# A change to a kernel

A Trainium2 kernel in raw Bass. Each change is traced through the code before it is run; then its result is given, and at the end why.

## The inputs

From the reference program:

~~~python
kernel_name = 'mk_seq_preln_d1_jaxref_r4_938cf9'
~~~

The reference program's inputs, by name, type and shape:

~~~text
L0_attn_hidden_states: float32 [8, 512, 512]
L0_attn_wq_a: float32 [384, 512]
L0_attn_q_norm_w: float32 [384]
L0_attn_wq_b: float32 [3072, 384]
L0_attn_wkv_a: float32 [192, 512]
L0_attn_kv_norm_w: float32 [128]
L0_attn_wkv_b: float32 [4096, 128]
L0_attn_wo: float32 [512, 2048]
L0_ffn_gate_w: float32 [512, 1536]
L0_ffn_up_w: float32 [512, 1536]
L0_ffn_down_w: float32 [1536, 512]
L0_ffn_gate_scale: float32 [1536]
L0_ffn_up_scale: float32 [1536]
L0_ffn_down_scale: float32 [512]
~~~

## The kernel

This version passes the check below. Parts that the changes do not touch are left out, as marked.

~~~python
from contextlib import ExitStack
import concourse.bass as bass
import numpy as np
from concourse import mybir
F32 = mybir.dt.float32
F16 = mybir.dt.float16
F8 = mybir.dt.float8e4
I32 = mybir.dt.int32
U16 = mybir.dt.uint16
ALU = mybir.AluOpType
ACT = mybir.ActivationFunctionType
AX_X = mybir.AxisListType.X
P = 128
B, S, H = 8, 512, 512
NH = 16
QL, KL = 384, 128
DN, DR, DV = 128, 64, 128
DQK = DN + DR
FF = 1536
NT = S // P
NK = H // P
# ... lines 22 to 24 left out
EPS_LN = 1e-5
EPS_RMS = 1e-6
XS = 2.0**6
# ... lines 28 to 37 left out
PROJ = 1.0 / (XS * WS)
# ... lines 39 to 54 left out
B_PLAIN = 2
N_DUO = NH // 2 - 1
HB = H // 2
# ... lines 58 to 70 left out
RSQRT_OPS = 9
RMS_N = RSQRT_OPS
def build(nc, x, w_a, w_pe, w_nope, w_k, w_v, w_o, norm_cols, kv_norm_row, w_ffn,
          gate_scale, up_scale, down_scale, ident_d, cos_d, sin_d, out):
    ctx = ExitStack()
    with ctx:
        def sb(name, shape, dt):
            return ctx.enter_context(nc.sbuf_tensor(name, shape, dt))
        def sem(name):
            return ctx.enter_context(nc.semaphore(name))
        WA = sb("WA", [P, 2, NK, QL + KL + DR], F16)
        WAB = sb("WAB", [P, 2, NH, QL], F16)
        WPE = sb("WPE", [P, 2, NQ, NH * DR], F16)
        WVO = sb("WVO", [P, NH, 2, H], F16)
        WFF = sb("WFF", [P, 3 * NK * FF], F16)
        W3 = WFF[:, :].rearrange("p (c w k f) -> p c w k f", c=NF, w=3, k=NK)
        WG, WU, WD = W3[:, :, 0], W3[:, :, 1], WFF[:, :].rearrange("p (c w d) -> p c w d", c=NF, w=3)[:, :, 2]
        ident = sb("ident", [P, P], F32)
        cosT = sb("cosT", [P, NT, HR], F32)
        sinT = sb("sinT", [P, NT, HR], F32)
        gsc = sb("gsc", [P, NF], F32)
        usc = sb("usc", [P, NF], F32)
        ncol = sb("ncol", [P, NQ + 1], F32)
        bn = sb("bn", [P, NT, 6], F32)
        mv = sb("mv", [P, NT, 2], F32)
        ss = sb("ss", [P, NT, 2], F32)
        rs_v = sb("rs_v", [P, 8], F32)
        rs_y = sb("rs_y", [P, 8], F32)
        rs_t = sb("rs_t", [P, 8], F32)
        rs_u = sb("rs_u", [P, 8], F32)
        rs_x = sb("rs_x", [P, NT], F32)
        rs_s = sb("rs_s", [P, NT, 2], F32)
        mx = sb("mx", [P, NT], F32)
        shift = sb("shift", [P, NT], F32)
        esum = sb("esum", [P, 2, NT], F32)
        dsum = sb("dsum", [P, NT], F32)
        rden = sb("rden", [P, NT], F32)
# ... lines 108 to 113 stand in the diff
            size = {F32: 4, F16: 2, F8: 1, U16: 2}[dt]
            n = int(np.prod(shape))
            assert at % 4 == 0 and n * size % 4 == 0 and at + n * size <= ARENA_B, (at, shape)
            v = arena[:, at // 4:(at + n * size) // 4]
            if dt is not F32:
                v = v.bitcast(dt)
            if len(shape) == 1:
                return v
            names = "abcde"[:len(shape)]
            return v.rearrange(f"p ({' '.join(names)}) -> p {' '.join(names)}",
                               **{c: s for c, s in zip(names, shape)})
        at = [0]
        def take(nbytes):
            a = at[0]
            at[0] += nbytes
# ... lines 129 to 133 left out
        XN2 = carve(o_pbuf, F32, NT, H)
        TH = carve(o_pbuf, F32, 2, S)
        GT = carve(o_pbuf + 4096, F32, 2, S)
        YT = carve(o_pbuf, F32, NT, H)
        FT = carve(o_pbuf + 8192, F32, 2, S)
        FU = carve(o_pbuf + 12288, F16, 4, 2, S)
        DSC = carve(o_pbuf + 20480, F32, H)
# ... lines 141 to 176 left out
        XHL = carve(o_pbuf + 8192, F16, 2, NT, H)
        XR = carve(o_xr, F32, NT, H)
        XN = carve(o_xn, F32, NT, H)
        XT1 = carve(o_xn, F16, 2, NT, NK, P)
        STG = carve(o_xt, F16, 2, NT, H)
        STG_FIRST = WFF[:, 3 * NK * FF - 2 * NT * H:].rearrange("p (a t h) -> p a t h", a=2, t=NT)
        assert at[0] <= ARENA_B, at[0]
# ... lines 184 to 189 left out
        assert 8 * n_blk == 2 * N_DUO * 2 * H
        T32 = carve(o_misc, F32, 4, HB)
        XE = carve(o_misc, F32, 2, HB)
        dsum_duo = sb("dsum_duo", [P, 2, NT], F32)
        rden_duo = sb("rden_duo", [P, 2, NT], F32)
# ... lines 195 to 200 left out
        o_gk = (3 * NK * FF - 2 * NT * H) // 2
        g_k = wff32[:, o_gk:o_gk + NH * KL].rearrange("p (h n) -> p h n", h=NH)
        g_kn = carve(o_qpe + 1024 + 4 * NH * KL, F32, KL)
        o_gv = (3 * NK * FF - 2 * NT * H) // 2 - NH * KL
# ... lines 205 to 234 left out
        TURN_STEPS = {7: (0, 0), 9: (1, 0), 11: (0, 1), 12: (1, 1)}
        def by_pool(b, i, t):
            return (b - B_PLAIN) * (2 * N_DUO + N_TWO) + (2 * i + t - 1 if i < N_TWO else i + N_TWO + 1)
        def by_act(b, i, t):
            return (b - B_PLAIN) * (6 * N_DUO - N_TWO) + (2 * i if i < N_TWO else 3 * i - N_TWO) + t + 1
        def halves_landed(b, i):
            return (b * (NH // 2) + i // 2) * 32
        def half_cols(half):
            return slice(2 * half * P, 2 * half * P + 2 * P)
        def any_bank(n):
            return SC[:, n, :] if n < 4 else bank[n - 4][:, :]
        s = {n: sem(n) for n in (
            "ld_id", "ld_const", "ld_ncol", "ld_a", "ld_pe", "ld_k", "ld_v", "ld_x", "ld_res", "ld_dsc",
# ... lines 248 to 254 stand in the diff
            "sp", "ex", "ph", "pl", "den", "rden", "ctp", "cth", "ctl", "outp", "outr",
            "gu", "th", "gt", "ft", "fh", "fl", "dn", "yt", "yo", "yv",
            "sq", "t_plain", "t_sum", "t_hi", "t_lo", "t_out", "dsn", "rdn", "nm", "nm3", "x_hi", "x_sum", "x_lo", "w_early", "w_late",
        )}
        f_ld = [sem(f"f_ld{i}") for i in range(2)]
        qt_t = [sem(f"qt_t{half}") for half in range(2)]
        q1_t = [sem(f"q1_t{i}") for i in range(2)]
        x_t = [[sem(f"x_t{p}{half}") for half in range(2)] for p in range(2)]
        p_t = [[sem(f"p_t{i}{h}") for h in range(2)] for i in range(2)]
        ld_x0 = [sem(f"ld_x0{t}") for t in range(NT)]
        ld_nope = [sem(f"ld_nope{q}") for q in range(4)]
        ld_o = [sem(f"ld_o{q}") for q in range(4)]
        class Chain:
            def __init__(self, eng, name, base):
                self.eng, self.sem, self.base, self.n = eng, s[name], base, 0
            def add(self, ins):
                self.n += 1
                ins.then_inc(self.sem, 1)
            def wait(self):
                self.eng.wait_ge(self.sem, self.base + self.n)
            def link(self, ins):
                self.add(ins)
                self.wait()
        def tile(t):
            return slice(t * P, (t + 1) * P)
# ... lines 280 to 325 left out
        def _(sp):
# ... lines 327 to 353 left out
            def prob_rows_hi(g, par, half):
                two = slice(2 * half, 2 * half + 2)
                sp.wait_ge(s["ph"], NT * g + 2 * half + 2)
                sp.sem_inc(s["turn"])
                sp.dma_start_transpose(PT[:, par, 0, two].rearrange("p t k q -> p (t k) q"),
                                       PH[:, par, two, :].rearrange("p t k -> p (t k)")).then_inc(p_t[par][half], 16)
            def prob_rows_lo(g, par, half):
                two = slice(2 * half, 2 * half + 2)
                sp.wait_ge(s["pl"], 2 * g + half + 1)
                sp.sem_inc(s["turn"])
                sp.dma_start_transpose(PT[:, par, 1, two].rearrange("p t k q -> p (t k) q"),
                                       PL[:, par, two, :].rearrange("p t k -> p (t k)")).then_inc(p_t[par][half], 16)
# ... lines 366 to 401 left out
            def next_input(b):
                sp.wait_ge(s["qkv"], (b + 1) * 2 * NT)
# ... lines 404 to 406 left out
                for half in range(2):
                    two = slice(2 * half, 2 * half + 2)
                    sp.dma_start(XN[:, two], xb[bass.ds(b + 1, 1), :, two].rearrange("a p t d -> (a p) t d")).then_inc(
                        s["ld_x"], 16)
            def turn_input(b, p, stg):
                sp.wait_ge(s["xs"], (b + 1) * 2 * NT)
                for half in range(2):
                    two = slice(2 * half, 2 * half + 2)
                    sp.sem_inc(s["turn"])
                    sp.dma_start_transpose(XT1[:, p, two].rearrange("p t k q -> p (t k) q"),
                                           stg[:, p, two, :].rearrange("p t h -> p (t h)")).then_inc(s["xt1"], 16)
            def turn_input_part(b, p, half):
                two = slice(2 * half, 2 * half + 2)
                sp.wait_ge(s["xs"], b * 2 * NT + 4 + 2 * p + 4 * half - 2 * p * half)
                sp.sem_inc(s["turn"])
                sp.dma_start_transpose(XT1[:, p, two].rearrange("p t k q -> p (t k) q"),
                                       STG[:, p, two, :].rearrange("p t h -> p (t h)")).then_inc(s["xt1"], 16)
            def turn_rows(b, half):
                two = slice(2 * half, 2 * half + 2)
                for p, made in enumerate(("xth", "xtl")):
                    sp.wait_ge(s[made], (b + 1) * NT + 2 * half + 2)
                    sp.sem_inc(s["turn"])
                    sp.dma_start_transpose(XTT[:, p, two].rearrange("p t k q -> p (t k) q"),
                                           XHL[:, p, two, :].rearrange("p t h -> p (t h)")).then_inc(x_t[p][half], 16)
            def query_rows(a, half):
                two = slice(2 * half, 2 * half + 2)
                for p, made in enumerate(("qsh", "qsl")):
                    sp.wait_ge(s[made], a * NT + 2 * half + 2)
                    sp.sem_inc(s["turn"])
                    sp.dma_start_transpose(QT[:, p, two].rearrange("p t k q -> p (t k) q"),
                                           query_halves(a)[:, p, two, :].rearrange("p t n -> p (t n)")).then_inc(qt_t[half], 16)
# ... lines 438 to 467 left out
            def batch(b, last, first=False, plain=False, ahead=True):
                base = b * NH
                stg = STG_FIRST if first else STG
                for i in range(NH):
# ... lines 472 to 489 left out
                    if i == (0 if plain else 1) and not first:
                        sp.wait_ge(s["stored"], b * (16 * NT))
                        sp.dma_start(XR, xb[bass.ds(b, 1)].rearrange("a p t d -> (a p) t d")).then_inc(s["ld_res"], 16)
# ... lines 493 to 506 left out
                sp.dma_start(DSC, down_scale.rearrange("(a d) -> a d", a=1).broadcast_to((P, H))).then_inc(s["ld_dsc"], 16)
# ... lines 508 to 510 left out
                if first:
                    sp.wait_ge(s["qkv"], 2 * 2 * NT)
# ... lines 513 to 533 left out
                for t in range(NT):
# ... lines 535 to 538 left out
                    sp.dma_start(ob[bass.ds(b, 1), :, t].rearrange("a p d -> (a p) d"), XR[:, t]).then_inc(s["stored"], 16)
# ... lines 540 to 550 left out
            sp.dma_start(XR, x[0].rearrange("(t p) d -> p t d", p=P)).then_inc(s["ld_res"], 16)
# ... lines 552 to 566 left out
        def _(pe):
# ... lines 568 to 595 left out
            def x_transposes(u, t, src):
                pe.wait_ge(s["xn"], u * NT + t + 1)
                for k in range(NK):
                    m = pe.transpose(SC[:, t, tile(k)], src[:, t, tile(k)], ident[:])
                m.then_inc(s["xtp"], 1)
            def latent(which, t, setup=False, a=None):
                xt = (lambda p, k: XT[:, p, k, tile(t)]) if setup else (lambda p, k: XT1[:, p, t, k, :])
                c0, c1 = (0, QL) if which == "q" else (QL, NA)
                dst = latent_banks(setup, a)[which][t][:, 0:c1 - c0]
                for k in range(NK):
                    m = mul3(pe, dst, lambda p: xt(p, k), lambda p: WA[:, p, k, c0:c1], k == 0, k == NK - 1)
                m.then_inc(s["qkv"], 1)
            def first_latent():
                dst = latent_banks(True)["q"][0][:, 0:QL]
                pe.wait_ge(s["w_hi"], N_A)
                pe.wait_ge(s["xth"], 1)
                for p, q in ((0, 0), (0, 1), (1, 0)):
                    if q == 1:
                        pe.wait_ge(s["w_lo"], N_A)
                    if p == 1:
                        pe.wait_ge(s["xtl"], 1)
# ... lines 617 to 619 left out
                m.then_inc(s["qkv"], 1)
            def setup_latents():
                first_latent()
                for t in range(1, NT):
                    pe.wait_ge(s["xth"], t + 1)
                    pe.wait_ge(s["xtl"], t + 1)
# ... lines 626 to 713 left out
            def values_by_halves(b, par, dsts, ready=(), halves=range(2)):
                for half in halves:
# ... lines 716 to 718 left out
                    cols, two = slice(2 * half * P, 2 * half * P + 2 * P), slice(2 * half, 2 * half + 2)
# ... lines 720 to 853 left out
            def attention(b, last, first):
# ... lines 855 to 896 left out
                pe.wait_ge(s["xt1"], (b + 1) * 64)
# ... lines 898 to 941 left out
            def ffn(b, last, first):
# ... lines 943 to 1030 left out
                elif first:
                    for t in range(NT):
                        if t == 2:
                            pe.wait_ge(s["outr"], (b + 1) * (NH * NT))
                            latent("k", 3, a=b + 1)
                        pe.wait_ge(s["lat"], (b + 1) * (2 * NT) + (2, 3, 5, 6)[t])
                        x_transposes(u, t, XN2)
# ... lines 1038 to 1041 left out
                for c in range(1, NF):
# ... lines 1043 to 1048 left out
                    elif c >= 2 and not (last and c == NF - 1):
# ... lines 1050 to 1077 left out
        def _(act):
            def absorbed_hi(m):
                act.wait_ge(s["ab_psum"], m + 1)
                _, _, src, dst, scale = ab_step(m)
                act.activation(dst(0), by_head(src), ACT.Copy, scale=scale).then_inc(s["w_hi"], 1)
            def absorbed_copy(m):
# ... lines 1084 to 1087 left out
                act.activation(WST[:, m % 4, :], src, ACT.Copy, scale=scale).then_inc(s["ab_cp"], 1)
            def absorbed_first_halves(m):
                act.wait_ge(s["ab_cp"], m - N_AB_FIRST + 1)
                act.activation(ab_step(m)[3](0), by_head(WST[:, m % 4, :]), ACT.Copy).then_inc(s["ab_hi"], 1)
            def absorbed_both(m):
                act.wait_ge(s["ab_psum"], m + 1)
                _, _, src, dst, scale = ab_step(m)
                act.activation(dst(0), by_head(src), ACT.Copy, scale=scale).then_inc(s["ab_hi"], 1)
                absorbed_copy(m)
            def output_hi(h):
                act.wait_ge(s["vo_psum"], h + 1)
                src, dst, scale = vo_step(h)
                act.activation(dst(0), src, ACT.Copy, scale=scale).then_inc(s["w_hi"], 1)
            def round_half(c):
# ... lines 1102 to 1107 left out
                act.activation(f_b8[q], f_ring[q], ACT.Copy, scale=0.5, saturate=False).then_inc(s["f_b"], 1)
            def round_rest(c):
                k, q = c % 2, f_set(c)
                act.wait_ge(s["f_a"], c + 1)
                act.activation(WFF[:, c * FC:(c + 1) * FC], f_a8[q], ACT.Copy).then_inc(s["f_aw"], 1)
                act.wait_ge(s["f_b"], c + 1)
                if c >= 2:
                    act.wait_ge(s["f_free"], c - 1)
                act.activation(f_b16[k], f_b8[q], ACT.Copy, scale=2.0).then_inc(s["f_bw"], 1)
            def x_hi(u, tiles=range(NT)):
                for t in tiles:
                    act.wait_ge(s["xtp"], (u if u < 2 else 2) * NT + t + 1)
                    act.activation(XT[:, 0, :, tile(t)], SC[:, t, :].rearrange("p (k n) -> p k n", k=NK), ACT.Copy,
                                   scale=XS).then_inc(s["xth"], 1)
# ... lines 1122 to 1129 stand in the diff
                src = latent_banks(setup, a)[which][t]
                act.wait_ge(s["qkv"], a * (2 * NT) + (i + 1))
                if not (setup and i == 0):
                    act.wait_ge(s["ssq"], a * (2 * NT) + i)
                col = 0 if which == "q" else 1
                act.activation(JUNK[:, 0:n], src[:, 0:n], ACT.Square, scale=float(PROJ / np.sqrt(n)),
                               accum_out=ss[:, t, col:col + 1]).then_inc(s["ssq"], 1)
                act.activation(raw, src[:, 0:QL if which == "q" else KL + DR], ACT.Copy).then_inc(s["lat"], 1)
            def kv_hi(a):
                if isinstance(a, int) and a == 0:
                    act.wait_ge(s["set_chain"], 2 * RMS_N)
                for t in range(NT):
                    m = act.activation(KV[:, 0, t, :], KN[:, t, :], ACT.Copy, scale=rs_s[:, t, 1:2])
                m.then_inc(s["kvh"], 1)
            def queries_hi(a, t):
                if isinstance(a, int) and a == 0:
                    act.wait_ge(s["set_chain"], RMS_N)
                elif t == 0:
                    act.wait_ge(s["rms_chain"], a * RMS_N)
                act.activation(query_halves(a)[:, 0, t, :], QN[:, t, :], ACT.Copy, scale=rs_s[:, t, 0:1]).then_inc(s["qsh"], 1)
            def kpe_hi(a):
                act.wait_ge(s["kr"], a + 1)
                for half in range(2):
                    act.activation(KPN[:, :, half * DR:(half + 1) * DR], KR, ACT.Copy).then_inc(s["kph"], 1)
            def rot_hi(a, n):
                half, t = n // NT, n % NT
                act.wait_ge(s["rot"], a * 2 * N_ROT + 2 * n + 2)
                act.activation(QPE[:, half * 8:half * 8 + 8, t, DR * (t % 2):DR * (t % 2) + DR],
                               rot_buf(a, n).rearrange("p (h d) -> p h d", h=NH // 2), ACT.Copy).then_inc(s["qpeh"], 1)
# ... lines 1159 to 1185 left out
            def qa_hi(g, par):
                act.wait_ge(s["qap"], g + 1)
                act.activation(QA[:, par, 0, :], BQ[:, :], ACT.Copy, scale=QDOWN).then_inc(s["qah"], 1)
            def probs(g, par, first, landed=None, context_of=None):
                for t in range(NT):
                    if t == NT - 1 and context_of is not None:
                        context_hi(*context_of)
                    act.wait_ge(s["shift"], NT * g + t + 1)
                    if not first and t % 2 == 0:
                        act.wait_ge(s["pl"], 2 * g - 1 + t // 2)
                    if landed is not None and t % 2 == 0:
                        act.wait_ge(p_t[par][t // 2], landed)
                    act.activation(P32[:, t, :], SC[:, t, :], ACT.Exp, scale=EXP_SCALE, bias=shift[:, t:t + 1],
                                   accum_out=esum[:, par, t:t + 1]).then_inc(s["ex"], 1)
                    act.activation(PH[:, par, t, :], SC[:, t, :], ACT.Exp, scale=EXP_SCALE,
                                   bias=shift[:, t:t + 1]).then_inc(s["ph"], 1)
            def probs_divided(b, i):
                g, par, n = b * NH + i, i % 2, (b - B_PLAIN) * (2 * N_DUO) + i
                for t in range(NT):
                    act.wait_ge(s["shift"], NT * g + t + 1)
                    if i > 1 and t % 2 == 0:
                        act.wait_ge(s["pl"], 2 * (b * NH + exps_free(i)) + 1 + t // 2)
                    act.activation(exps(i)[:, t, :], SC[:, t, :], ACT.Exp, scale=EXP_SCALE, bias=shift[:, t:t + 1],
# ... lines 1209 to 1211 left out
                for t in range(NT):
# ... lines 1213 to 1217 left out
                    if t == NT - 1 or t == NT - 2 and i < N_TWO:
                        act.wait_ge(s["nm3"], by_pool(b, i, t))
                        act.activation(PH[:, par, t, :], exps(i)[:, t, :], ACT.Copy).then_inc(s["ph"], 1)
                    else:
                        act.activation(PH[:, par, t, :], exps(i)[:, t, :], ACT.Copy,
# ... lines 1223 to 1236 left out
            def sum_hi(j):
# ... lines 1238 to 1240 left out
                act.activation(WVO[:, 2 * j].rearrange("p a n -> p (a n)"), T32.rearrange("p m n -> p (m n)"),
                               ACT.Copy).then_inc(s["t_hi"], 1)
            def context_hi(b, i):
                j = i // 2
                act.wait_ge(s["cth"], b * N_CT + i + 1)
                if i % 2 == 0:
                    act.wait_ge(s["outp"], b * (NH * NT) + max(0, 8 * j - 8))
                    act.activation(XP[j % 2][:, 0, X_E1], BC[:, 0:HB], ACT.Copy, scale=1.0 / NS).then_inc(s["x_hi"], 1)
# ... lines 1249 to 1252 left out
            def context_half_hi(b, half, banks=VBANK_END[1], n0=NH):
# ... lines 1254 to 1257 left out
                act.activation(CT[:, 0, cols], banks[half][:, cols], ACT.Copy, scale=CS).then_inc(s["cth"], 1)
            def squares(b, t, made):
# ... lines 1260 to 1262 left out
                act.activation(XN2[:, t, :], XR[:, t, :], ACT.Square, scale=-float(H), bias=row_sum[:, t:t + 1],
                               accum_out=row_sq[:, t:t + 1]).then_inc(s["sq"], 1)
            def next_rows_hi(b, t):
                act.wait_ge(s["x32"], b * NT + t + 1)
# ... lines 1267 to 1269 left out
                else:
                    act.wait_ge(s["xs"], b * 2 * NT + 2 * t)
                act.activation(STG[:, 0, t, :], XN[:, t, :], ACT.Copy).then_inc(s["xs"], 1)
            def attention(b, last, first, plain):
# ... lines 1274 to 1288 left out
                elif plain:
# ... lines 1290 to 1302 left out
                elif plain:
# ... lines 1304 to 1315 left out
                for k in range(2):
# ... lines 1317 to 1329 left out
                    if not last:
                        latent(b + 1, k)
# ... lines 1332 to 1334 left out
                elif plain:
# ... lines 1336 to 1347 left out
                latent(b + 1, 2)
                if not plain:
                    context_half_hi(b, 0, VBANK_LATE, NH - 1)
                    context_half_hi(b, 1, VBANK_LATE, NH - 1)
                for t in range(NT):
                    squares(b, t, (b * NH + NH - 1) * NT + t + 1)
                if first:
                    for i in range(3, 2 * NT - 2):
                        latent(b + 1, i)
                    x_hi(b + 1, (0, 1))
                    latent(b + 1, 2 * NT - 2)
                    x_hi(b + 1, (2, 3))
                    latent(b + 1, 2 * NT - 1)
                    return
                latent(b + 1, 3)
# ... lines 1363 to 1371 stand in the diff
                def tanh(c):
                    par = c % 2
                    act.wait_ge(s["gu"], 2 * (b * NF + c) + 1)
                    act.activation(TH[:, par, :], GBANK(c)[:, :], ACT.Tanh, scale=gsc[:, c:c + 1]).then_inc(s["th"], 1)
                def fused_hi(c):
                    act.wait_ge(s["ft"], b * NF + c + 1)
                    if c >= 4:
                        act.wait_ge(s["dn"], b * (NF - 1 + NT) + c - 3)
                    act.activation(FU[:, c % 4, 0, :], FT[:, c % 2, :], ACT.Copy).then_inc(s["fh"], 1)
                def small_work(c):
                    if c in (2, 3):
                        queries_hi(b + 1, 2 * c - 4)
                        queries_hi(b + 1, 2 * c - 3)
                    if c == 4:
                        kv_hi(b + 1)
                for c in range(NF):
# ... lines 1388 to 1395 left out
                    if chunk is not None:
# ... lines 1397 to 1407 left out
                    if chunk is not None:
# ... lines 1409 to 1416 left out
            for k in range(N_A):
                act.activation(WA[:, 0, k, :], g_a[:, k, :], ACT.Copy, scale=WS).then_inc(s["w_hi"], 1)
            x_hi(0)
            def rope_weights_hi(j):
                act.activation(WPE[:, 0, j, :], g_pe[:, j, :], ACT.Copy,
                               scale=ncol[:, j:j + 1]).then_inc(s["w_hi"], 1)
            for i in range(3):
                latent(0, i, True)
# ... lines 1425 to 1427 left out
            for i in range(3, 6):
                latent(0, i, True)
            queries_hi(0, 0)
            queries_hi(0, 1)
            latent(0, 6, True)
            queries_hi(0, 2)
            queries_hi(0, 3)
            latent(0, 7, True)
# ... lines 1436 to 1445 left out
        def _(dve):
            def split_lo(dst, src, scale, hi):
                return dve.scalar_tensor_tensor(out=dst, in0=src, scalar=scale, in1=hi, op0=ALU.mult, op1=ALU.subtract)
            def weights_lo(n, src, dst, scale):
                dve.wait_ge(s["w_hi"], n + 1)
                split_lo(dst(1), src, scale, dst(0)).then_inc(s["w_lo"], 1)
            def round_chunk(c):
                k, q = c % 2, f_set(c)
                dve.wait_ge(f_ld[k], 16 * (c // 2) + 16)
                if c >= 2:
                    dve.wait_ge(s["f_aw"], c - 1)
                dve.tensor_scalar(f_a8[q], f_ring[q], 240.0, -240.0, ALU.min, ALU.max,
                                  saturate=False).then_inc(s["f_a"], 1)
            def clip_chunk(c):
                k = c % 2
                dve.wait_ge(s["f_bw"], c + 1)
                if c >= 1:
                    dve.wait_ge(s["f_free"], c)
                dve.tensor_scalar(f_clip, f_b16[k], 240.0, -240.0, ALU.min, ALU.max).then_inc(s["f_clip"], 1)
            def join_chunk(c):
# ... lines 1466 to 1480 stand in the diff
                    elif k == 0:
                        link(dve.tensor_scalar(as_v(ve), v, eps, None, ALU.add))
                    elif k == 1:
                        link(dve.tensor_scalar(y.bitcast(I32), ve.bitcast(I32), -0.5, float(RSQRT_MAGIC), ALU.mult,
                                                  ALU.add))
                    elif k in (2, 6):
                        link(dve.tensor_tensor(t, y, y, ALU.mult))
                    elif k == 3:
                        link(dve.scalar_tensor_tensor(out=t, in0=t, scalar=third, in1=ve, op0=ALU.mult, op1=ALU.mult))
                    elif k == 4:
                        link(dve.scalar_tensor_tensor(out=u, in0=t, scalar=-1.25 * scale / third, in1=t, op0=ALU.add,
                                                         op1=ALU.mult))
                    elif k == 5:
                        link(dve.scalar_tensor_tensor(out=y, in0=u, scalar=1.875 * scale, in1=y, op0=ALU.add,
                                                         op1=ALU.mult))
                    elif k == 7:
                        link(dve.scalar_tensor_tensor(out=t, in0=t, scalar=-0.5 / scale ** 2, in1=ve, op0=ALU.mult,
                                                         op1=ALU.mult))
                    else:
                        link(dve.scalar_tensor_tensor(out=y if out is None else out, in0=as_v(t) if out is not None else t,
                                                         scalar=1.5, in1=as_v(y) if out is not None else y, op0=ALU.add,
                                                         op1=ALU.mult))
            LN_N = 9 + RSQRT_OPS
            LN2_N = 1 + RSQRT_OPS
            LN3_N = 1 + 2 * RSQRT_OPS
# ... lines 1506 to 1508 left out
            def setup_stats():
                ch = Chain(dve, "ln_chain", 0)
                for t in range(NT):
                    dve.wait_ge(ld_x0[t], 16)
                    ch.add(dve.bn_stats(bn[:, t, :], XN[:, t, :]))
                ch.wait()
                ch.add(dve.memset(rs_t[:, 0:NT], 0.0))
                for t in range(NT):
                    ch.add(dve.bn_aggr(mv[:, t, :], bn[:, t, :]))
                ch.wait()
                rsqrt(ch, mv[:, :, 1], NT, EPS_LN)
                assert ch.n == LN_N
            def layer_norm(dst, src, tiles=range(NT)):
                for t in tiles:
                    dve.tensor_scalar(dst[:, t, :], src[:, t, :], mv[:, t, 0:1], rs_y[:, t:t + 1], ALU.subtract,
                                      ALU.mult).then_inc(s["xn"], 1)
            def x_lo(u, tiles=range(NT)):
                for t in tiles:
                    dve.wait_ge(s["xth"], u * NT + t + 1)
                    split_lo(XT[:, 1, :, tile(t)], SC[:, t, :].rearrange("p (k n) -> p k n", k=NK), XS,
# ... lines 1529 to 1535 stand in the diff
                ch = Chain(dve, "ln1_chain", b * LN1_N + done)
                if part < 2:
                    dve.wait_ge(s["ld_x"], b * 32 + 32)
                    for k in (2 * part, 2 * part + 1):
                        ch.add(dve.bn_stats(bn[:, k, :], XN[:, k, :]))
                    ch.wait()
                elif part == 2:
                    ch.add(dve.memset(rs_t[:, 0:NT], 0.0))
                    for k in range(NT):
                        ch.add(dve.bn_aggr(mv[:, k, :], bn[:, k, :]))
                    ch.wait()
                else:
                    rsqrt(ch, mv[:, :, 1], NT, EPS_LN, range(0, 6) if part == 3 else range(6, RSQRT_OPS), out=rs_x[:],
                          scale=XS)
                assert done + ch.n == (2, 4, 9, 15, LN1_N)[part]
            def next_rows(b, t):
                if t == 0:
                    dve.wait_ge(s["ln1_chain"], (b + 1) * LN1_N)
                dve.tensor_scalar(XN[:, t, :], XN[:, t, :], mv[:, t, 0:1], rs_x[:, t:t + 1], ALU.subtract,
                                  ALU.mult).then_inc(s["x32"], 1)
            def latents_norm(a, part):
                first, end = ((0, 3), (3, 6), (6, RSQRT_OPS))[part]
                if first == 0:
                    dve.wait_ge(s["ssq"], (a + 1) * 2 * NT)
                ch = Chain(dve, "rms_chain", (a - 1) * RMS_N + first)
                rsqrt(ch, ss[:, :, :], 2 * NT, EPS_RMS, range(first, end), out=rs_s[:, :, :], scale=QS * PROJ)
                if end == RSQRT_OPS:
                    assert first + ch.n == RMS_N
                    dve.wait_ge(s["lat"], (a + 1) * 2 * NT)
            def setup_roots(col, first=0, end=RSQRT_OPS):
                if first == 0:
                    dve.wait_ge(s["ssq"], (col + 1) * NT)
                ch = Chain(dve, "set_chain", col * RMS_N + first)
                rsqrt(ch, ss[:, :, col], NT, EPS_RMS, range(first, end), at=col * NT, out=rs_s[:, :, col],
                      scale=QS * PROJ)
                if end == RSQRT_OPS:
                    dve.wait_ge(s["lat"], (col + 1) * NT)
            def keys_lo(a):
                dve.wait_ge(s["kvh"], a + 1)
                for t in range(NT):
                    m = split_lo(KV[:, 1, t, :], KN[:, t, :], rs_s[:, t, 1:2], KV[:, 0, t, :])
                m.then_inc(s["kvl"], 1)
            def queries_lo(a, t):
                dve.wait_ge(s["qsh"], a * NT + t + 1)
                split_lo(query_halves(a)[:, 1, t, :], QN[:, t, :], rs_s[:, t, 0:1], query_halves(a)[:, 0, t, :]).then_inc(s["qsl"], 1)
            def rot_products(a, n, src):
# ... lines 1582 to 1585 left out
                pair = src.rearrange("p (h d two) -> p h d two", d=HR, two=2)
                for m, tab in enumerate((cosT, sinT)):
                    r = dve.tensor_tensor(
                        TRG[:, n % 2, m].rearrange("p (h d two) -> p h d two", d=HR, two=2), pair,
                        tab[:, t, :].unsqueeze(1).unsqueeze(3).broadcast_to((P, NH // 2, HR, 2)), ALU.mult)
                r.then_inc(s["rot4"], 1)
            def rot_lo(a, n):
                half, t = n // NT, n % NT
                heads = slice(half * 8, half * 8 + 8)
                dve.wait_ge(s["qpeh"], a * N_ROT + n + 1)
                hi, lo = (slice(DR * o, DR * o + DR) for o in (t % 2, 1 - t % 2))
                dve.tensor_tensor(QPE[:, heads, t, lo], rot_buf(a, n).rearrange("p (h d) -> p h d", h=NH // 2),
                                  QPE[:, heads, t, hi], ALU.subtract).then_inc(s["qpel"], 1)
# ... lines 1599 to 1630 left out
            def qa_lo(g, par):
                dve.wait_ge(s["qah"], g + 1)
                split_lo(QA[:, par, 1, :], BQ[:, :], QDOWN, QA[:, par, 0, :]).then_inc(s["qal"], 1)
            def maxima(g):
                for t in range(NT):
# ... lines 1636 to 1638 left out
                    dve.tensor_scalar(shift[:, t:t + 1], mx[:, t:t + 1], -EXP_SCALE, LN_BOOST, ALU.mult,
                                      ALU.add).then_inc(s["shift"], 1)
            def sums_of_head(g, par, to=rden):
                dve.wait_ge(s["ex"], NT * g + NT)
                dve.tensor_scalar(dsum[:], esum[:, par, :], KS * VS * CS, None, ALU.mult).then_inc(s["den"], 1)
# ... lines 1644 to 1648 left out
            def context(n, cols, src=BC, hi=True):
                if hi:
                    dve.wait_ge(s["ctp"], n + 1)
                    dve.tensor_scalar(CT[:, 0, cols], src[:, cols], CS, None, ALU.mult).then_inc(s["cth"], 1)
                dve.wait_ge(s["cth"], n + 1)
                split_lo(CT[:, 1, cols], src[:, cols], CS, CT[:, 0, cols]).then_inc(s["ctl"], 1)
            def add_out(g, t, banks=OBANK, by=rden, sums=None):
                done = g * NT if g < B_PLAIN * NH else order_of_head(g // NH, g % NH)
                if t == 0:
                    dve.wait_ge(s["rden"], sums_done(g))
                    if g >= B_PLAIN * NH:
                        dve.wait_ge(s["outr"], done)
                dve.wait_ge(s["outp"], done + t + 1)
                dve.scalar_tensor_tensor(out=XR[:, t, :], in0=banks[t], scalar=by[:, t:t + 1],
                                         in1=XR[:, t, :], op0=ALU.mult, op1=ALU.add, accum_out=sums).then_inc(s["outr"], 1)
            def reciprocals(b, i, halves=range(2)):
                g, par = b * NH + i, i % 2
                for half in halves:
                    two = slice(2 * half, 2 * half + 2)
                    dve.wait_ge(s["ex"], NT * g + 2 * half + 2)
                    for t in (2 * half, 2 * half + 1):
                        dve.tensor_scalar(dsum_duo[:, par, t:t + 1], esum[:, par, t:t + 1], 1.0 / NS, None,
                                          ALU.mult).then_inc(s["dsn"], 1)
                    dve.wait_ge(s["dsn"], ((b - B_PLAIN) * (2 * N_DUO) + i) * 4 + 2 * half + 2)
                    dve.reciprocal(rden_duo[:, par, two], dsum_duo[:, par, two]).then_inc(s["rdn"], 1)
            def context_rows(b, i):
# ... lines 1675 to 1682 left out
                dve.tensor_scalar(x, BC[:, :].rearrange("p (m n) -> p m n", m=2), 1.0 / NS, None,
                                  ALU.mult).then_inc(s["cth"], 1)
            def context_lo(b, i):
# ... lines 1686 to 1691 left out
                else:
                    split_lo(XP[j % 2][:, 1, X_E1], BC[:, 0:HB], 1.0 / NS, XP[j % 2][:, 0, X_E1]).then_inc(s["ctl"], 1)
# ... lines 1694 to 1703 left out
            def add_to(k, bank):
                _, i, n = ADDS[k]
                to = XR[:, 2 * i:2 * i + 2, n * HB:(n + 1) * HB]
                dve.scalar_tensor_tensor(out=to, in0=bank[:, :].rearrange("p (t n) -> p t n", t=2),
                                         scalar=1.0 / (KS * VS), in1=to, op0=ALU.mult, op1=ALU.add).then_inc(s["outr"], 1)
            def add_last(b, k, done):
                add_late(b, k, 10 if k in (4, 5) else k + 1, done)
            def add_late(b, k, made, done):
                dve.wait_ge(s["outp"], order_of_duo(b, N_DUO - 1) + made)
                dve.wait_ge(s["outr"], order_of_duo(b, N_DUO - 1) + done)
# ... lines 1714 to 1798 left out
            def end_of_attention(b):
                g, u, n = b * NH + NH - 1, b + 1, b * N_CT + NH - 1
                cols = [slice(2 * half * P, 2 * half * P + 2 * P) for half in range(2)]
                ch = Chain(dve, "ln_chain", norms_done(b))
# ... lines 1803 to 1811 left out
                def norm(half):
                    two = (2 * half, 2 * half + 1)
# ... lines 1814 to 1816 left out
                    dve.wait_ge(s["sq"], b * NT + 2 * half + 2)
                    ch.wait()
# ... lines 1819 to 1855 left out
            def last_of_attention(b, first):
# ... lines 1857 to 1870 left out
                if b < B_PLAIN:
                    context(n - 2, slice(0, S))
# ... lines 1873 to 1885 left out
                context(n - 1, slice(0, S), BQ)
# ... lines 1887 to 1893 left out
                half_context = lambda half: context(n + half, slice(2 * half * P, 2 * half * P + 2 * P),
                                                    (VBANK_LAST if b < B_PLAIN else VBANK_LATE)[half], b < B_PLAIN)
                if b >= B_PLAIN:
                    duo_adds(b, N_DUO - 1, (0, 1, 2, 3))
                    half_context(0)
                    for k, done in ((6, 4), (7, 4), (4, 6), (5, 4)):
                        add_late(b, k, 8 if k in (4, 5) else k - 1, done)
# ... lines 1901 to 1903 left out
                    half_context(1)
                ch = Chain(dve, "ln_chain", norms_done(b))
                for t in range(NT):
                    add_out(g, t, OBANK if b < B_PLAIN else OBANK_LATE, sums=row_sum[:, t:t + 1])
                def means():
                    dve.wait_ge(s["outr"], g * NT + NT)
                    ch.add(dve.tensor_scalar(mv[:, :, 0], row_sum[:], 1.0 / H, None, ALU.mult))
                if first:
                    means()
                    dve.wait_ge(s["sq"], NT)
                    ch.wait()
                    rsqrt(ch, row_sq[:], NT, EPS_LN, of=1.0 / H ** 3)
                    assert ch.n == LN2_N
# ... lines 1917 to 1931 stand in the diff
                x_rows_lo(b, 3)
            def ffn(b, last, first):
                def tile_step(c):
                    n, par = b * NF + c, c % 2
                    dve.wait_ge(s["th"], n + 1)
                    dve.scalar_tensor_tensor(out=GT[:, par, :], in0=TH[:, par, :], scalar=1.0, in1=GBANK(c)[:, :],
                                             op0=ALU.add, op1=ALU.mult).then_inc(s["gt"], 1)
                    dve.wait_ge(s["gt"], n + 1)
                    dve.wait_ge(s["gu"], 2 * n + 2)
                    if c >= 2:
                        dve.wait_ge(s["fl"], n - 1)
                    dve.scalar_tensor_tensor(out=FT[:, par, :], in0=UBANK(c)[:, :], scalar=usc[:, c:c + 1],
                                             in1=GT[:, par, :], op0=ALU.mult, op1=ALU.mult).then_inc(s["ft"], 1)
                for c in range(NF):
                    made = ffn_made(c) if first else None
                    chunk = ffn_chunk(c) if first else None
                    if made is not None:
                        clip_chunk(made)
                    if chunk is not None and c != 2:
                        round_chunk(chunk)
                    if made is not None:
                        join_chunk(made)
                    tile_step(c)
                    if chunk is not None and c == 2:
# ... lines 1956 to 1981 left out
                for t in range(NT):
                    dve.wait_ge(s["dn"], b * (NF - 1 + NT) + NF - 1 + t + 1)
                    dve.scalar_tensor_tensor(out=YT[:, t], in0=SC[:, t, :], scalar=1.0 / FS, in1=DSC, op0=ALU.mult,
                                             op1=ALU.mult).then_inc(s["yt"], 1)
                    if last and t >= 2:
                        dve.wait_ge(s["yt"], b * NT + t + 1)
                        dve.tensor_tensor(XR[:, t, :], XR[:, t, :], YT[:, t], ALU.add).then_inc(s["yv"], 1)
# ... lines 1989 to 1998 left out
            layer_norm(XN, XN)
            dve.wait_ge(s["ld_ncol"], 16)
            cc = Chain(dve, "c_cols", 0)
            cc.add(dve.tensor_scalar(ncol[:, 0:NQ], ncol[:, 0:NQ], WS, None, ALU.mult))
            cc.add(dve.tensor_scalar(ncol[:, NQ:NQ + 1], ncol[:, NQ:NQ + 1], VS, None, ALU.mult))
# ... lines 2004 to 2007 left out
            cc.add(dve.scalar_tensor_tensor(out=usc[:], in0=usc[:], scalar=FS / (2 * XS * XS), in1=gsc[:],
                                            op0=ALU.mult, op1=ALU.mult))
            cc.wait()
            cc.link(dve.tensor_scalar(gsc[:], gsc[:], 0.5 / XS, None, ALU.mult))
# ... lines 2012 to 2017 left out
        def _(pool):
            def rotate(a, n):
# ... lines 2020 to 2022 left out
                rq = rot_buf(a, n).rearrange("p (n two) -> p n two", two=2)
# ... lines 2024 to 2026 left out
            def keys_rotate(a):
# ... lines 2028 to 2033 left out
                kc.wait()
# ... lines 2035 to 2037 left out
                kc.wait()
# ... lines 2039 to 2044 left out
            def head(g, par, halves=range(2)):
                for half in halves:
                    two = slice(2 * half, 2 * half + 2)
# ... lines 2048 to 2061 left out
            def next_norm(b, t, stg):
                n = b * 2 * NT + 2 * t
                if t == 0:
                    pool.wait_ge(s["ln1_chain"], (b + 1) * (9 + RSQRT_OPS))
                    pool.sem_inc(s["turn"])
                pool.tensor_scalar(XN[:, t, :], XN[:, t, :], mv[:, t, 0:1], rs_x[:, t:t + 1], ALU.subtract,
                                   ALU.mult).then_inc(s["x32"], 1)
                pool.wait_ge(s["x32"], b * NT + t + 1)
                pool.sem_inc(s["turn"])
                pool.tensor_copy(stg[:, 0, t, :], XN[:, t, :]).then_inc(s["xs"], 1)
                pool.wait_ge(s["xs"], n + 1)
                pool.tensor_tensor(stg[:, 1, t, :], XN[:, t, :], stg[:, 0, t, :], ALU.subtract).then_inc(s["xs"], 1)
            def next_rows_lo(b, t):
                pool.wait_ge(s["x32"], b * NT + t + 1)
                pool.wait_ge(s["xs"], b * 2 * NT + 2 * t + 1)
                pool.tensor_tensor(STG[:, 1, t, :], XN[:, t, :], STG[:, 0, t, :], ALU.subtract).then_inc(s["xs"], 1)
# ... lines 2078 to 2106 left out
            def head_divided(b, i):
# ... lines 2108 to 2110 left out
                for t in (NT - 2, NT - 1) if i < N_TWO else (NT - 1,):
                    pool.tensor_tensor(exps(i)[:, t, :], exps(i)[:, t, :], rden_duo[:, par, t:t + 1].broadcast_to((P, S)),
                                       ALU.mult).then_inc(s["nm3"], 1)
# ... lines 2114 to 2117 left out
                for half in range(2):
                    two = slice(2 * half, 2 * half + 2)
# ... lines 2120 to 2129 left out
            def rotated_halves(a, n):
                half, t = n // NT, n % NT
                heads = slice(half * 8, half * 8 + 8)
                hi, lo = (slice(DR * o, DR * o + DR) for o in (t % 2, 1 - t % 2))
# ... lines 2134 to 2136 left out
                pool.tensor_copy(QPE[:, heads, t, hi], raw).then_inc(s["qpeh"], 1)
                pool.wait_ge(s["qpeh"], a * N_ROT + n + 1)
                pool.tensor_tensor(QPE[:, heads, t, lo], raw, QPE[:, heads, t, hi], ALU.subtract).then_inc(s["qpel"], 1)
# ... lines 2140 to 2202 left out
            def ffn(b, last, first):
# ... lines 2204 to 2216 left out
                for t in range(2 if last else NT):
                    pool.wait_ge(s["yt"], b * NT + t + 1)
                    pool.tensor_tensor(XR[:, t, :], XR[:, t, :], YT[:, t], ALU.add).then_inc(s["yo"], 1)
# ... lines 2220 to 2223 left out
            pool.tensor_tensor(g_k, g_k, g_kn.unsqueeze(1).broadcast_to((P, NH, KL)), ALU.mult).then_inc(s["k_scaled"], 1)
# ... lines 2225 to 2284 left out
~~~

## The check

Each version is built for the chip and then run in the instruction-level simulator with its race detector on. The run must end, and the outputs must be finite and agree with the reference within bounds. A version can fail by a data race, a semaphore race, a deadlock, NaN or inf, wrong values, a read of memory that it has not written, or a refusal by the build. The simulator fills memory that was never written with NaN and refuses most reads of bytes that still belong to an earlier tile. The race detector takes semaphore waits and drains, with what follows from them, as order. Queue order serves between TensorE's matmuls and transposes, except in the row-tile case below; on another engine it does not order a compute instruction's write after an earlier compute instruction's read, whatever the distance. It also counts as data races, when nothing orders them, two engines on one PSUM bank and 32-partition quadrant, reads included; two matmuls from different row tiles of one tiling mode into one bank and quadrant; and two Pool instructions in which different Q7 cores both read or both write the same 16 partitions, the cores being counted from each operand's start partition. A wait on an engine's compute instruction covers its earlier compute instructions. Most reads of SBUF or PSUM bytes last written under another tensor's name are refused, padding included.

## Change 1, to the kernel above

~~~diff
--- before.py
+++ after.py
@@ -108,6 +108,7 @@
         rden_end = sb("rden_end", [P, NT], F32)
         row_sum = sb("row_sum", [P, NT], F32)
         row_sq = sb("row_sq", [P, NT], F32)
+        rs_n = sb("rs_n", [P, NT], F32)
         ARENA_B = 109056
         arena = sb("arena", [P, ARENA_B // 4], F32)
         def carve(at, dt, *shape):
@@ -248,7 +249,7 @@
             "stored", "turn", "c_cols", "k_scaled", "ab_psum", "vo_psum", "w_hi", "w_lo", "ab_cp", "ab_hi", "ab_lo",
             "f_a", "f_aw", "f_b", "f_bw", "f_clip", "f_diff", "f_free",
             "ln_chain", "set_chain", "rms_chain", "k_chain",
-            "ln1_chain", "x32", "xs", "xt1", "xn", "xtp", "xth", "xtl", "qkv", "ssq",
+            "ln1_chain", "x32", "xs", "xt1", "xn", "nb", "xtp", "xth", "xtl", "qkv", "ssq",
             "kvh", "kvl", "qsh", "qsl", "kt_t", "kr", "kph", "kpl",
             "qpp", "rot4", "rot", "qpeh", "qpel",
             "lat", "qap", "qah", "qal", "mxr", "shift",
@@ -1122,8 +1123,9 @@
             def x_rows_hi(b, t):
                 if t == 0:
                     act.wait_ge(s["ctp"], (b + 1) * N_CT)
-                act.wait_ge(s["xn"], (b + 1) * NT + t + 1)
-                act.activation(XHL[:, 0, t, :], XN2[:, t, :], ACT.Copy, scale=XS).then_inc(s["xth"], 1)
+                act.wait_ge(s["nb"], (b - 1) * 2 + t // 2 + 1)
+                act.activation(XHL[:, 0, t, :], XR[:, t, :], ACT.Identity, scale=rs_y[:, t:t + 1],
+                               bias=rs_n[:, t:t + 1]).then_inc(s["xth"], 1)
             def latent(a, i, setup=False):
                 which, t = latents_order(setup)[i]
                 n, raw = (QL, QN[:, t, :]) if which == "q" else (KL, KRAW[:, t, :])
@@ -1363,9 +1365,9 @@
                 x_rows_hi(b, 0)
                 x_rows_hi(b, 1)
                 latent(b + 1, 4)
-                latent(b + 1, 5)
                 x_rows_hi(b, 2)
                 x_rows_hi(b, 3)
+                latent(b + 1, 5)
                 latent(b + 1, 6)
                 latent(b + 1, 7)
             def ffn(b, last, first):
@@ -1466,15 +1468,17 @@
                 k = c % 2
                 dve.wait_ge(s["f_clip"], c + 1)
                 dve.tensor_tensor(f_clip, f_b16[k], f_clip, ALU.subtract).then_inc(s["f_diff"], 1)
-            def rsqrt(ch, v, n, eps, ops=range(RSQRT_OPS), at=0, out=None, scale=1.0, of=None, within=None):
+            def rsqrt(ch, v, n, eps, ops=range(RSQRT_OPS), at=0, out=None, scale=1.0, of=None, within=None, alone=True):
                 ve, y, t, u = rs_v[:, at:at + n], rs_y[:, at:at + n], rs_t[:, at:at + n], rs_u[:, at:at + n]
                 as_v = (lambda a: a.rearrange("p (a b) -> p a b", a=v.shape[1])) if len(v.shape) == 3 else lambda a: a
                 third = float(np.sqrt(0.375 * scale))
                 def link(ins):
                     ch.add(ins)
+                    done = ch.n
                     if within is not None and k in within:
                         within[k]()
-                    ch.wait()
+                    if alone:
+                        dve.wait_ge(ch.sem, ch.base + done)
                 for k in ops:
                     if k == 0 and of is not None:
                         link(dve.tensor_scalar(as_v(ve), v, of, eps, ALU.mult, ALU.add))
@@ -1529,7 +1533,7 @@
                              XT[:, 0, :, tile(t)]).then_inc(s["xtl"], 1)
             def x_rows_lo(b, t):
                 dve.wait_ge(s["xth"], (b + 1) * NT + t + 1)
-                split_lo(XHL[:, 1, t, :], XN2[:, t, :], XS, XHL[:, 0, t, :]).then_inc(s["xtl"], 1)
+                split_lo(XHL[:, 1, t, :], XN2[:, t, :], 1.0, XHL[:, 0, t, :]).then_inc(s["xtl"], 1)
             LN1_N = 9 + RSQRT_OPS
             def next_norm(b, part):
                 done = (0, 2, 4, 9, 15)[part]
@@ -1917,15 +1921,27 @@
                     layer_norm(XN2, XR)
                     x_lo(u)
                     return
-                lo, hi = row_sq[:, 0:2], row_sq[:, 2:4]
+                front, rear = row_sq[:, 0:2], row_sq[:, 2:4]
+                def rear_step(k, alone=False, within=None):
+                    if k == 0:
+                        dve.wait_ge(s["sq"], b * NT + NT)
+                    rsqrt(ch, rear, 2, EPS_LN, range(k, k + 1), at=2, scale=XS, of=1.0 / H ** 3, alone=alone,
+                          within=None if within is None else {k: within})
+                def shift(two):
+                    dve.scalar_tensor_tensor(out=rs_n[:, two], in0=mv[:, two, 0], scalar=-1.0, in1=rs_y[:, two],
+                                             op0=ALU.mult, op1=ALU.mult).then_inc(s["nb"], 1)
                 dve.wait_ge(s["sq"], b * NT + 2)
-                rsqrt(ch, lo, 2, EPS_LN, range(0, 1), of=1.0 / H ** 3)
-                means()
-                rsqrt(ch, lo, 2, EPS_LN, range(1, RSQRT_OPS), of=1.0 / H ** 3)
-                layer_norm(XN2, XR, (0, 1))
-                dve.wait_ge(s["sq"], b * NT + NT)
-                rsqrt(ch, hi, 2, EPS_LN, at=2, of=1.0 / H ** 3,
-                      within={1: lambda: x_rows_lo(b, 0), 3: lambda: x_rows_lo(b, 1)})
+                rsqrt(ch, front, 2, EPS_LN, scale=XS, of=1.0 / H ** 3,
+                      within={0: means, 6: lambda: rear_step(0), 7: lambda: rear_step(1), 8: lambda: rear_step(2)})
+                shift(slice(0, 2))
+                ch.wait()
+                rear_step(3, True, lambda: layer_norm(XN2, XR, (0,)))
+                rear_step(4, True, lambda: layer_norm(XN2, XR, (1,)))
+                rear_step(5, True)
+                rear_step(6, True, lambda: x_rows_lo(b, 0))
+                rear_step(7, True, lambda: x_rows_lo(b, 1))
+                rear_step(8, True)
+                shift(slice(2, 4))
                 assert ch.n == LN3_N
                 layer_norm(XN2, XR, (2, 3))
                 x_rows_lo(b, 2)
~~~

### Trace

1. The diff, in order.
 - New tile `rs_n` [P, NT] F32, 16 bytes per partition.
 - New semaphore `nb`.
 - `x_rows_hi` waits `nb` instead of `xn`, and reads `XR`, `rs_y` and `rs_n` instead of `XN2`; it writes `XHL[:, 0, t]`.
 - ACT issues `latent(b + 1, 5)` after rows 2 and 3.
 - `rsqrt` gains `alone`; its link waits for its own count `done`, and not at all when `alone=False`.
 - `x_rows_lo` uses scale 1.0.
 - The tail of `last_of_attention` interleaves the two half norms, with the new `shift` writing `rs_n`.

2. Space. The main printed tiles come to WA 9216, WAB 24576, WPE 12288 (with NQ = 3), WVO 32768, WFF 36864, ident 512, cos/sin 1024 and arena 109056, which is 226304 bytes. The small printed tiles add about 656. With 16 more this is 226976, against 229376 active bytes per partition. Other `sb` calls may sit in left-out lines, so the total cannot be closed, but nothing printed overflows. One more semaphore fits: the printed lists hold 124 with `nb`, of the 256 on the core, of which some are reserved.

3. Values. With `scale=XS`, third² = 0.375·XS, so op 4 gives 0.375·XS·w² − 1.25·XS·w and op 5 adds 1.875·XS, which scales y by 64. Op 7 divides by scale², so op 8 keeps the factor. `rs_y` is then 64/std and `rs_n` = −mean·64/std. ACT forms XR·rs_y + rs_n, which is 64 times the normalised row. `XN2` also carries 64, so the low half with scale 1.0 is XN2 − hi. The two roundings differ by fp32 ulps, which lo absorbs. This closes.

4. Operand legality. `Identity` takes [P, 1] scale and bias operands, as the Trainium skill's ScalarE page states. `shift` reads `mv[:, two, 0]` and `rs_y[:, two]`, both [P, 2] fp32 in SBUF. The local name `shift` hides the outer tile only inside `last_of_attention`; `maxima` keeps its own outer reference.

5. Chain counts, from the base. Front op 0 is 1, means 2, front ops 1 to 6 are 3 to 8, rear op 0 is 9, front op 7 is 10, rear op 1 is 11, front op 8 is 12, rear op 2 is 13, and rear ops 3 to 8 are 14 to 19. LN3_N = 1 + 18 = 19, so the assert holds and later bases stay right. A nested `rsqrt` has its own `k`, so the outer dictionary lookup is not disturbed. Increments come from one in-order engine, so a wait on 8 with 9 outstanding has one meaning.

6. `nb` counts. For b = 1, rows 0 and 1 wait for 1, and rows 2 and 3 for 2. For b = 6 they wait for 11 and 12. Each pass through the tail makes two. The first batch returns before it, and `x_hi` with its third `xtp` set points to the last batch taking the other route, though its branch is left out.

7. Is ACT's new read ordered? Front `shift` follows a wait for count 12, so op 8's `rs_y[0:2]` and means are complete; `nb` then covers them. Rear `shift` follows `rear_step(8, True)`, which waits for 19. `XR` is complete because means waited `outr` at g·NT + NT. `XHL` reuse is held by the kept `ctp` wait, with `squares` already ahead in the neighbouring pbuf bytes.

8. Are later overwrites ordered after ACT's reads? The rear half writes `rs_y[2:4]` while ACT reads columns 0 and 1, which are different bytes. The next full `rs_y` writer, `latents_norm`, waits for all `ssq`; ACT's latents 5 to 7 come after the row work and cover it. `rs_n` is rewritten a batch later, after `x_rows_lo` waited `xth`. `TH` and `GT` overlay `XN2`, but `gu` needs the turned rows, which need `xtl`. These close.

9. Deadlock over the moved latent? ACT rows 2 and 3 wait for `nb` 2. DVE on the way needs `sq` (earlier on ACT) and `xth` of rows 0 and 1, both issued before rows 2 and 3. No printed DVE line there needs latent 5. This closes.

10. Does `x_rows_lo` still see `XN2`, now that `xth` no longer implies `xn`? Row 0 is normalised after rear op 3; rear op 4 waits for count 15, which covers it. Row 1 is covered by rear op 5 waiting for 16. Rows 0 and 1 close.

11. Rows 2 and 3 do not close by semaphore. The order is rear `shift`, norm 2, norm 3, `x_rows_lo(2)`, `x_rows_lo(3)`. `xth` for row 2 comes from `nb`, which precedes norm 2. The read of `XN2[2]` follows its write with norm 3 between, and `XN2[3]` has the row 2 split between.

12. The same shape appears in the rear chain. Rear op 1 (11) reads `rs_v[2:4]` from 9 when only 8 has been waited for, with front op 7 between. Rear op 2 (13) reads `rs_y[2:4]` from 11 with only 10 waited for, front op 8 between. Rear op 3 follows a full `ch.wait()`.

13. Are steps 11 and 12 races? All are DVE read-after-write with one DVE instruction between. The Trainium skill's VectorE page reports stale data between consecutive instructions, and that one intervening DVE operation removes it. The check denies queue order to a write after an earlier read at any distance; none of these is that kind. Rear ops 0 to 2 write `rs_v`, `rs_y` and `rs_t` columns with no pending reader. Ops 5 and 6, which do rewrite bytes just read, run with `alone=True`. The exposed pairs thus fall outside the stated refusal, though no stated rule grants them order in full.

14. Weighing. Values, counts, cross-engine reads and reuse close. The riskiest new access is the `XN2[2]` read in `x_rows_lo(b, 2)`; what separates it from its write is the `layer_norm(XN2, XR, (2, 3))` instruction for row 3. A pass is the more likely forecast; a data race there or at rear op 1 is the alternative.

Verdict before the run: it passes the check (chance of passing: 60 in 100).

### Result

The version failed with a data race.

~~~text
RaceCondition: Single-core race (core 0)
READ(rs_v) without proper synchronization with prior op WRITE(rs_v) which is DVE instruction #862, but this READ is only synchronized with DVE instructions through #861.
Prior Instruction I-20931 : DVE TensorScalarPtr wait:S[sq]>=8 out=[dt.float32@rs_v_set+2:[[8, 128], [1, 2]]] in=[dt.float32@row_sq_set+2:[[4, 128], [1, 2]], 0.000000007450580596923828, 0.00001] op0=AluOpType.mult reverse0=False op1=AluOpType.add reverse1=False apply_transpose=False is_tensor_scalar_addr=False is_scalar_tensor_tensor=False is_tensor_tensor_scan=False negate_second_output=False  update:S[ln_chain]++1
Current Instruction I-20934 : DVE TensorScalarPtr out=[dt.int32@rs_y_set+2:[[8, 128], [1, 2]]] in=[dt.int32@rs_v_set+2:[[8, 128], [1, 2]], -0.5, 1597463007] op0=AluOpType.mult reverse0=False op1=AluOpType.add reverse1=False apply_transpose=False is_tensor_scalar_addr=False is_scalar_tensor_tensor=False is_tensor_tensor_scan=False negate_second_output=False  update:S[ln_chain]++1
~~~

## Trying a fix

Step 12 found it: write #862 is rear op 0 (count 9), the `rs_v` reader is rear op 1, and #861 is front op 6 (count 8). Rear op 2 on `rs_y` and step 11's `XN2` rows likewise need waits; an instruction between is no order.

~~~diff
--- before.py
+++ after.py
@@ -1533,4 +1533,5 @@
                              XT[:, 0, :, tile(t)]).then_inc(s["xtl"], 1)
             def x_rows_lo(b, t):
+                dve.wait_ge(s["xn"], (b + 1) * NT + t + 1)
                 dve.wait_ge(s["xth"], (b + 1) * NT + t + 1)
                 split_lo(XHL[:, 1, t, :], XN2[:, t, :], 1.0, XHL[:, 0, t, :]).then_inc(s["xtl"], 1)
@@ -1926,4 +1927,6 @@
                     if k == 0:
                         dve.wait_ge(s["sq"], b * NT + NT)
+                    elif k < 3:
+                        dve.wait_ge(ch.sem, ch.base + ch.n - 1)
                     rsqrt(ch, rear, 2, EPS_LN, range(k, k + 1), at=2, scale=XS, of=1.0 / H ** 3, alone=alone,
                           within=None if within is None else {k: within})
~~~

Rear op 1 now waits for 9 and rear op 2 for 11; the front increments 10 and 12 still outstanding follow on the same engine. `x_rows_lo` waits for `xn` of its own row, with the count `x_rows_hi` used before the change. No count or space changes, and every awaited instruction is already issued. The risk left is an access in left-out lines that the old `xn` wait ordered. Chance of passing: 85 in 100.

The patched version passed the check.

The run confirms, in the simulator and not on a chip, that both hunks together suffice. The patch cures the fault with completion waits. Rear op 1 no longer issues before rear op 0 has completed, nor rear op 2 before rear op 1. Neither hunk was run alone, so the need for the `xn` hunk rests on the code: for rows 2 and 3 no other wait covers the write of `XN2` before `x_rows_lo` reads it, while for rows 0 and 1 the order was already there.

## Why change 1 failed

The rule is the check's: off TensorE, this detector takes only semaphore waits and drains, with what follows from them, as order. Before the change every link's `ch.wait()` covered all counts issued so far, and ACT's `xn` wait stood behind `xth`. For the chip it is unclear: the Trainium skill's VectorE page measured that one intervening DVE operation removes stale reads, in other cases, and says AWS's compiler treats such a pair as needing a semaphore.

The trace in hindsight. Step 12 found the exact pair, and step 13 then dismissed it. It took the check's sentence about a write after an earlier read as the only case refused, and let a chip measurement about one intervening operation stand in for the checker's rule. The check says the detector "takes semaphore waits and drains, with what follows from them, as order" and grants queue order between TensorE's matmuls and transposes, except in the row-tile case that it describes. Applied to the counts already on the page, that settles the forecast.

Step 11 was also right in its facts: `XN2` rows 2 and 3 had lost their cover once `xth` came from `nb`. The patched version closes that with the `xn` wait. Step 14's riskiest access was this later one; the `rs_v` pair comes earlier on DVE.

To carry over. When a chain's link is changed to wait for its own count while other steps are interleaved, check for each interleaved access that a wait or a drain covers the earlier access it must follow. A wait on a later compute instruction of the same engine covers an earlier compute instruction's access too, as for `XN2` rows 0 and 1. An instruction in between on VectorE is no order for this race detector.
